# Expert weight ring widened from 22 to 23 slots, the last slot in three pieces, with one gather buffer fewer

A Trainium2 kernel in raw Bass, reviewed for correctness before it was run.

## The reference

~~~python
import numpy as np
import jax
import jax.numpy as jnp
def _softmax(x, axis=-1):
    return jax.nn.softmax(x, axis=axis)
def _gelu(x):
    return jax.nn.gelu(x, approximate=True)
def _silu(x):
    return jax.nn.silu(x)
def _sigmoid(x):
    return jax.nn.sigmoid(x)
def _layernorm(x, axis=-1, eps=1e-05):
    m = jnp.mean(x, axis=axis, keepdims=True)
    v = jnp.var(x, axis=axis, keepdims=True)
    return (x - m) / jnp.sqrt(v + eps)
def _scatter_add(tgt, idx, src, axis=0):
    return tgt.at[idx].add(src)
def _segment_sum(src, seg, n):
    return jax.ops.segment_sum(src, seg, n)
kernel_name = 'mk_gps_d1_gnn_r8_c30f04'
def setup_inputs(seed: int=0):
    np.random.seed(seed)
    _w = jnp.asarray
    def _rec_inputs():
        import jax
        import jax.numpy as jnp
        _gk = jax.random.key(seed)
        x = -0.0002117 + 1 * jax.random.normal(jax.random.fold_in(_gk, 1), (1250, 512), jnp.float32)
        src = jax.random.randint(jax.random.fold_in(_gk, 2), (20000,), 0, 1250, jnp.int32)
        dst = jnp.minimum((1250 * jax.random.uniform(jax.random.fold_in(_gk, 3), (20000,)) ** 2.0).astype(jnp.int32), 9999)
        _o = jnp.argsort(dst, stable=True)
        src = src[_o]
        dst = dst[_o]
        return (x, src, dst)
    x, src, dst = _rec_inputs()
    def _L0_gnn_setup():
        import jax, jax.numpy as jnp
        import numpy as np
        BN_EPS = 1e-05
        def batch_norm(h, gamma, beta):
            mu = jnp.mean(h, axis=0)
            var = jnp.var(h, axis=0)
            return (h - mu) * jax.lax.rsqrt(var + BN_EPS) * gamma + beta
        key = jax.random.key(seed)
        ks = jax.random.split(key, 6)
        N, E, dim = (6250, 200000, 512)
        hidden = dim * 2
        x = jax.random.normal(ks[0], (N, dim), dtype=jnp.float32)
        edge_index = jax.random.randint(ks[1], (2, E), 0, N, dtype=jnp.int64)
        s1 = 1.0 / np.sqrt(dim)
        s2 = 1.0 / np.sqrt(hidden)
        return {'x': x, 'edge_index': edge_index, 'eps': jnp.float32(0.0), 'W1': jax.random.uniform(ks[2], (dim, hidden), jnp.float32, -s1, s1), 'b1': jnp.zeros((hidden,), jnp.float32), 'g1': jnp.ones((hidden,), jnp.float32), 'be1': jnp.zeros((hidden,), jnp.float32), 'W2': jax.random.uniform(ks[3], (hidden, dim), jnp.float32, -s2, s2), 'b2': jnp.zeros((dim,), jnp.float32), 'g2': jnp.ones((dim,), jnp.float32), 'be2': jnp.zeros((dim,), jnp.float32)}
    _L0_gnn_all = _L0_gnn_setup()
    _L0_gnn_in = {k: v for k, v in _L0_gnn_all.items() if k in ('eps', 'W1', 'b1', 'g1', 'be1', 'W2', 'b2', 'g2', 'be2')}
    del _L0_gnn_all
    def _L0_mix_setup():
        import jax, jax.numpy as jnp
        import numpy as np
        B, S, DM = (4, 1024, 512)
        H = 8
        D = DM // H
        def _feature_map(t):
            return jax.nn.elu(t) + 1.0
        key = jax.random.key(seed)
        ks = jax.random.split(key, 9)
        s = 1.0 / np.sqrt(DM)
        x = jax.random.normal(ks[0], (B, S, DM), dtype=jnp.float32)
        Wq = jax.random.normal(ks[1], (DM, DM), dtype=jnp.float32) * s
        bq = jnp.zeros((DM,), dtype=jnp.float32)
        Wk = jax.random.normal(ks[2], (DM, DM), dtype=jnp.float32) * s
        bk = jnp.zeros((DM,), dtype=jnp.float32)
        Wv = jax.random.normal(ks[3], (DM, DM), dtype=jnp.float32) * s
        bv = jnp.zeros((DM,), dtype=jnp.float32)
        Wp = jax.random.normal(ks[4], (DM, DM), dtype=jnp.float32) * s
        bp = jnp.zeros((DM,), dtype=jnp.float32)
        return {'x': x, 'Wq': Wq, 'bq': bq, 'Wk': Wk, 'bk': bk, 'Wv': Wv, 'bv': bv, 'Wp': Wp, 'bp': bp}
    _L0_mix_all = _L0_mix_setup()
    _L0_mix_in = {k: v for k, v in _L0_mix_all.items() if k in ('Wq', 'bq', 'Wk', 'bk', 'Wv', 'bv', 'Wp', 'bp')}
    del _L0_mix_all
    def _L0_ffn_setup():
        import jax, jax.numpy as jnp
        import numpy as np
        K_ACTIVE = 2
        CAP_FACTOR = 4
        def _route(x, hash_proj, k):
            logits = jnp.einsum('td,hde->hte', x, hash_proj)
            cand = jnp.argmax(logits, axis=-1)
            scores = jnp.take_along_axis(logits, cand[..., None], axis=-1)[..., 0]
            cand_t = cand.T
            scores_t = scores.T
            top_s, top_i = jax.lax.top_k(scores_t, k)
            sel = jnp.take_along_axis(cand_t, top_i, axis=1)
            return sel
        def _moe(x, sel, W1, W2):
            T, d = x.shape
            E = W1.shape[0]
            k = sel.shape[1]
            C = CAP_FACTOR * T * k // E
            se = sel.reshape(-1)
            oh = jax.nn.one_hot(se, E, dtype=jnp.int32)
            pos = jnp.take_along_axis(jnp.cumsum(oh, axis=0) - 1, se[:, None], axis=1)[:, 0]
            keep = pos < C
            posc = jnp.where(keep, pos, 0)
            xr = jnp.repeat(x, k, axis=0)
            xr = jnp.where(keep[:, None], xr, 0.0)
            buf = jnp.zeros((E, C, d), x.dtype).at[se, posc].add(xr)
            h = jax.nn.gelu(jnp.einsum('ecd,edf->ecf', buf, W1), approximate=False)
            y = jnp.einsum('ecf,efd->ecd', h, W2)
            out = y[se, posc] * keep[:, None].astype(x.dtype)
            return out.reshape(T, k, d)
        key = jax.random.key(seed)
        k1, k2, k3, k4 = jax.random.split(key, 4)
        B, S, D, F, E, H = (4, 256, 512, 256, 64, 4)
        hidden_states = jax.random.normal(k1, (B, S, D), dtype=jnp.float32)
        hash_proj = jax.random.normal(k2, (H, D, E), dtype=jnp.float32)
        W1 = jax.random.normal(k3, (E, D, F), dtype=jnp.float32) * (1.0 / np.sqrt(D))
        W2 = jax.random.normal(k4, (E, F, D), dtype=jnp.float32) * (1.0 / np.sqrt(F))
        return {'hidden_states': hidden_states, 'hash_proj': hash_proj, 'W1': W1, 'W2': W2}
    _L0_ffn_all = _L0_ffn_setup()
    _L0_ffn_in = {k: v for k, v in _L0_ffn_all.items() if k in ('hash_proj', 'W1', 'W2')}
    del _L0_ffn_all
    return {'x': x, 'src': src, 'dst': dst, 'L0_gnn_eps': _L0_gnn_in['eps'], 'L0_gnn_W1': _L0_gnn_in['W1'], 'L0_gnn_b1': _L0_gnn_in['b1'], 'L0_gnn_g1': _L0_gnn_in['g1'], 'L0_gnn_be1': _L0_gnn_in['be1'], 'L0_gnn_W2': _L0_gnn_in['W2'], 'L0_gnn_b2': _L0_gnn_in['b2'], 'L0_gnn_g2': _L0_gnn_in['g2'], 'L0_gnn_be2': _L0_gnn_in['be2'], 'L0_mix_Wq': _L0_mix_in['Wq'], 'L0_mix_bq': _L0_mix_in['bq'], 'L0_mix_Wk': _L0_mix_in['Wk'], 'L0_mix_bk': _L0_mix_in['bk'], 'L0_mix_Wv': _L0_mix_in['Wv'], 'L0_mix_bv': _L0_mix_in['bv'], 'L0_mix_Wp': _L0_mix_in['Wp'], 'L0_mix_bp': _L0_mix_in['bp'], 'L0_ffn_hash_proj': _L0_ffn_in['hash_proj'], 'L0_ffn_W1': _L0_ffn_in['W1'], 'L0_ffn_W2': _L0_ffn_in['W2']}
def reference(x, src, dst, L0_gnn_eps, L0_gnn_W1, L0_gnn_b1, L0_gnn_g1, L0_gnn_be1, L0_gnn_W2, L0_gnn_b2, L0_gnn_g2, L0_gnn_be2, L0_mix_Wq, L0_mix_bq, L0_mix_Wk, L0_mix_bk, L0_mix_Wv, L0_mix_bv, L0_mix_Wp, L0_mix_bp, L0_ffn_hash_proj, L0_ffn_W1, L0_ffn_W2):
    import jax
    import jax.numpy as jnp
    def _L0_gnn_ref(x, edge_index, eps, W1, b1, g1, be1, W2, b2, g2, be2):
        import jax, jax.numpy as jnp
        import numpy as np
        BN_EPS = 1e-05
        def batch_norm(h, gamma, beta):
            mu = jnp.mean(h, axis=0)
            var = jnp.var(h, axis=0)
            return (h - mu) * jax.lax.rsqrt(var + BN_EPS) * gamma + beta
        N = x.shape[0]
        src, dst = (edge_index[0], edge_index[1])
        agg = jax.ops.segment_sum(x[src], dst, num_segments=N)
        h = (1.0 + eps) * x + agg
        h = jax.nn.relu(batch_norm(h @ W1 + b1, g1, be1))
        h = h @ W2 + b2
        h = jax.nn.relu(batch_norm(h, g2, be2))
        return x + h
    def _L0_mix_ref(x, Wq, bq, Wk, bk, Wv, bv, Wp, bp):
        import jax, jax.numpy as jnp
        import numpy as np
        B, S, DM = (4, 1024, 512)
        H = 8
        D = DM // H
        def _feature_map(t):
            return jax.nn.elu(t) + 1.0
        b, s, _ = x.shape
        q = _feature_map(x @ Wq + bq).reshape(b, s, H, D)
        k = _feature_map(x @ Wk + bk).reshape(b, s, H, D)
        v = (x @ Wv + bv).reshape(b, s, H, D)
        kv = jnp.einsum('bshd,bshe->bhde', k, v)
        z = 1.0 / jnp.einsum('bshd,bhd->bsh', q, k.sum(axis=1))
        out = jnp.einsum('bshd,bhde,bsh->bshe', q, kv, z)
        out = out.reshape(b, s, H * D)
        return out @ Wp + bp
    def _L0_ffn_ref(hidden_states, hash_proj, W1, W2):
        import jax, jax.numpy as jnp
        import numpy as np
        K_ACTIVE = 2
        CAP_FACTOR = 4
        def _route(x, hash_proj, k):
            logits = jnp.einsum('td,hde->hte', x, hash_proj)
            cand = jnp.argmax(logits, axis=-1)
            scores = jnp.take_along_axis(logits, cand[..., None], axis=-1)[..., 0]
            cand_t = cand.T
            scores_t = scores.T
            top_s, top_i = jax.lax.top_k(scores_t, k)
            sel = jnp.take_along_axis(cand_t, top_i, axis=1)
            return sel
        def _moe(x, sel, W1, W2):
            T, d = x.shape
            E = W1.shape[0]
            k = sel.shape[1]
            C = CAP_FACTOR * T * k // E
            se = sel.reshape(-1)
            oh = jax.nn.one_hot(se, E, dtype=jnp.int32)
            pos = jnp.take_along_axis(jnp.cumsum(oh, axis=0) - 1, se[:, None], axis=1)[:, 0]
            keep = pos < C
            posc = jnp.where(keep, pos, 0)
            xr = jnp.repeat(x, k, axis=0)
            xr = jnp.where(keep[:, None], xr, 0.0)
            buf = jnp.zeros((E, C, d), x.dtype).at[se, posc].add(xr)
            h = jax.nn.gelu(jnp.einsum('ecd,edf->ecf', buf, W1), approximate=False)
            y = jnp.einsum('ecf,efd->ecd', h, W2)
            out = y[se, posc] * keep[:, None].astype(x.dtype)
            return out.reshape(T, k, d)
        B, S, D = hidden_states.shape
        x = hidden_states.reshape(B * S, D)
        sel = _route(x, hash_proj, K_ACTIVE)
        expert_outputs = _moe(x, sel, W1, W2)
        out = expert_outputs.mean(axis=1)
        return out.reshape(B, S, D)
    edge_index = jnp.stack([src, dst])
    xn = _layernorm(x, axis=-1)
    x = x + _L0_gnn_ref(xn, edge_index, L0_gnn_eps, L0_gnn_W1, L0_gnn_b1, L0_gnn_g1, L0_gnn_be1, L0_gnn_W2, L0_gnn_b2, L0_gnn_g2, L0_gnn_be2) + _L0_mix_ref(xn[None], L0_mix_Wq, L0_mix_bq, L0_mix_Wk, L0_mix_bk, L0_mix_Wv, L0_mix_bv, L0_mix_Wp, L0_mix_bp)[0]
    x = x + _L0_ffn_ref(_layernorm(x, axis=-1)[None], L0_ffn_hash_proj, L0_ffn_W1, L0_ffn_W2)[0]
    return x
_drawn_inputs = setup_inputs
def setup_inputs(seed=0):
    import zlib
    import numpy as np
    out = dict(_drawn_inputs(seed))
    spreads = {'L0_gnn_b1': (0.0, 2.0),
     'L0_gnn_g1': (1.0, 0.2),
     'L0_gnn_be1': (0.0, 0.1),
     'L0_gnn_b2': (0.0, 2.0),
     'L0_gnn_g2': (1.0, 0.2),
     'L0_gnn_be2': (0.0, 0.1),
     'L0_mix_bq': (0.0, 2.0),
     'L0_mix_bk': (0.0, 2.0),
     'L0_mix_bv': (0.0, 0.1),
     'L0_mix_bp': (0.0, 0.1)}
    factors = {'L0_mix_Wq': 12.218, 'L0_mix_Wk': 3.862}
    for name, (base, spread) in spreads.items():
        noise = np.random.default_rng([zlib.crc32(name.encode()), seed]).standard_normal(out[name].shape)
        drawn = base * np.exp(spread * noise) if base else spread * noise
        out[name] = jnp.asarray(drawn.astype(out[name].dtype))
    for name, factor in factors.items():
        out[name] = (out[name] * factor).astype(out[name].dtype)
    return out
~~~

## The kernel before

This version passed the check below.

Parts that the change does not touch are left out, as marked.

~~~python
import concourse.bass as bass
from concourse import mybir
from contextlib import ExitStack
import math
F32 = mybir.dt.float32
I32 = mybir.dt.int32
U32 = mybir.dt.uint32
BF16 = mybir.dt.bfloat16
F16 = mybir.dt.float16
F32R = mybir.dt.float32r
ALU = mybir.AluOpType
ACT = mybir.ActivationFunctionType
AX = mybir.AxisListType
N = 1250
NT = 10
D = 512
HID = 1024
NE = 20000
ET = 157
WIN = 28
WMAX, KSLOT = 44, 960
OHG = 4
SPREAD = 15
BATCH = [(0, 1), (1, 3), (3, 6), (6, 10)]
ROOTS = 2
NEWTON = 14
NX, NY = 6, 4
CH = [(0, 418), (418, 416), (834, 416)]
NEXP = 64
CAP = 156
FILL = 13
def rows(i):
    return min(128, N - 128 * i)
def window(t, m):
    a, b = 128 * t, min(128 * (t + m), NE)
    sigma = math.sqrt(128 * m) * N * max(a + b, 256) / (NE * NE)
    return 2 * math.ceil((N * (b * b - a * a) / (NE * NE) + 2 + 6 * sigma) / 2)
def edge_groups():
    best, pick = [0.0] * (ET + 1), [None] * ET
    for t in reversed(range(ET)):
        for m in range(1, min(4, ET - t) + 1):
            w = window(t, m)
            work = m * (33 + w) + 2 * (16 + w) + (best[t + m])
            if w <= WMAX and 5 * m * w <= KSLOT // 2 and (pick[t] is None or work < best[t]):
                best[t], pick[t] = work, (t, m, w)
    out, t = [], 0
    while t < ET:
        out.append(pick[t])
        t += pick[t][1]
    return out
GRP = edge_groups()
NG = len(GRP)
def front_schedule():
    due = []
    def at(t, *step):
        due.append((t, len(due), step))
    begin, pair, unit, turn = 12.0, 6.0, 2.7, 1.5
    spent = 0
    at(11.2, "prep", 0)
# ... lines 60 to 69 left out
    for q, (a, b) in enumerate(BATCH):
        at(8.3 + 1.7 * (b - 1) + 0.5, "sq" if q < ROOTS else "nwt", q)
        at(8.3 + 1.7 * (b - 1) + (0.9 if q < ROOTS else 5.0), "rr", q)
    for i in range(NT):
        k = begin + pair * i
        xt = k - (3.0 if i else 1.5)
        at(xt - 1.2, "xn", i)
        at(xt, "xt", i)
# ... lines 78 to 84 left out
        at(k + pair / 2 + 3.2, "xh", i)
    done = begin + pair * (NT + 0.95)
    at(done + 0.1, "ks")
    at(done + 0.2, "gts")
# ... lines 89 to 134 left out
LATE = 3
GROUPS = [(0, 4), (4, 8), (8, NT)]
XAT_AFTER = [[], [0], [1, 2], [3]]
ARGMAX = [(0, 3), (3, 5), (5, 7), (7, 9), (9, NT)]
# ... lines 139 to 218 left out
def gnn_mix_moe(nc, x_in, edg_in, chk_in, wcol_in, low_in, w1g, w2g, wqkvp, hp_in, vec_in, brow_in, cst_in, we_in, out):
    xn_d = nc.dram_tensor("xn_rows", [N, D], F32, kind="Internal").ap()
    xx_d = nc.dram_tensor("xx_rows", [N, D], F32, kind="Internal").ap()
    y_d = nc.dram_tensor("y_rows", [2 * N, D], F32, kind="Internal").ap()
    with ExitStack() as ctx:
        def sb(name, shape, dt=F32):
            return ctx.enter_context(nc.sbuf_tensor(name, shape, dt))
        def sem(name):
            return ctx.enter_context(nc.semaphore("s_" + name))
        mm, transpose = nc.tensor.matmul, nc.tensor.transpose
        V, A, G = nc.vector, nc.scalar, nc.gpsimd
        SPLIT, END = 20240, 44204
        cuts = [0, 5000, 10000, SPLIT, 27896, 32896, 36992, END]
        with ExitStack() as names:
            ROUND = [names.enter_context(nc.sbuf_tensor(f"ROUND_{q}", [128, cuts[q + 1] - cuts[q]], F32R))
                     for q in range(len(cuts) - 1)]
        BIG1 = sb("BIG1", [128, SPLIT])
        BIG2 = sb("BIG2", [128, END - SPLIT])
        def big(first, size):
            return BIG1[:, first:first + size] if first < SPLIT else BIG2[:, first - SPLIT:first - SPLIT + size]
        def rounded(first, size):
            q = max(k for k in range(len(ROUND)) if cuts[k] <= first)
            return ROUND[q][:, first - cuts[q]:first - cuts[q] + size]
        def by(ap, k):
            return ap.rearrange("p (k n) -> p k n", k=k)
        XA = sb("XA", [128, NT, D])
        CST = sb("CST", [128, 743])
        VEC = sb("VEC", [128, 45])
        XG4 = sb("XG4", [128, D])
        KSUM = sb("KSUM", [128, D])
        KVB = sb("KVB", [128, 4, 128])
        KSB = sb("KSB", [128, 4, 128])
        EXTRA = sb("EXTRA", [128, 4096])
        KS32 = by(EXTRA[:, 2048:2176], 4)
        EDG = by(EXTRA[:, 2176:2176 + 2 * ET].bitcast(I32), 2)
        LOROW = sb("LOROW", [1, NG], I32)
        FLAG = sb("FLAG", [1, 4])
        FLAGI = sb("FLAGI", [1, 4], I32)
        EST = sb("EST", [128, 4])
        DC = sb("DC", [128, 2])
        IC = sb("IC", [128, 2], I32)
        ST = sb("ST", [128, NT, 6])
        MV = sb("MV", [128, NT, 2])
        RR = sb("RR", [128, NT])
        NM = sb("NM", [128, NT])
        RP1 = sb("RP1", [128, NT])
        BST = sb("BST", [128, 2, 3, 6])
        BMV = sb("BMV", [128, 2, 8])
        NEG1 = sb("NEG1", [128, 1])
        BQ1 = sb("BQ1", [128, 4])
        OPE = sb("OPE", [128, 1])
        EPS = sb("EPS", [128, 1])
        TRIB = sb("TRIB", [128, 128], BF16)
        ONEB = sb("ONEB", [128, 128], BF16)
        TIDX = sb("TIDX", [128, 32], I32)
        SCIDX = sb("SCIDX", [128, 32], I32)
        PS = ctx.enter_context(nc.psum_tensor("PS", [128, 8, 512], F32))
        IDN = CST[:, 0:128]
        TRI = CST[:, 128:256]
        IOTA = CST[:, 256:544]
        BD = CST[:, 544:672]
        VAL = CST[:, 672:682]
        AID = CST[:, 682:702]
        ONE = CST[:, 742:743]
# ... lines 283 to 286 left out
        XT, HTL, HTH = by(big(XT0, 5000), 4), by(rounded(XT0, 5000), 4), by(rounded(XT0 + 5000, 5000), 4)
        HTHf = HTH.bitcast(F32)
        XN, XNL, XNH = by(big(XN0, 5120), NT), by(rounded(XN0, 5120), NT), by(rounded(XN0 + 5120, 5120), NT)
        XNHf, XNLf = XNH.bitcast(F32), XNL.bitcast(F32)
        AT16 = by(big(AT0, 6250).bitcast(F16), NT)
        ATR = [rounded(AT0 + 6400 + 418 * s, 418) for s in range(3)]
        QT = by(big(QT0, 5000), 4)
        QZL, QZH = by(rounded(QT0, 5000), 4), by(rounded(RW0, 5000), 4)
        QZHf = QZH.bitcast(F32)
        GTS = by(big(KK0, 2048), 4)
        TMP = by(big(TM0, 2048), 4)
        WV = by(big(TM0, 2048), 4)
        WK, WQ = by(big(RW0, 2048), 4), by(big(RW0 + 2048, 2048), 4)
        PHI = [TMP[:, 0, :], TMP[:, 2, :], big(KK0, 512), big(KK0 + 512, 512)]
        BK, BP = big(BR0, 512), KSB[:, :, :].rearrange("p r e -> p (r e)")
        KEYOH = by(big(XT0 + 5000, OHG * KSLOT // 2).bitcast(F16), OHG)
        SRCOH = big(XT0 + 7240, OHG * 256).bitcast(F16).rearrange("p (g m w) -> p g m w", g=OHG, m=4)
        KEYF, SMF, NSM = (big(XT0 + 8264 + ET * q, ET) for q in range(3))
        IOTA16 = big(XT0 + 5000 + OHG * KSLOT // 2, NT * WMAX // 2).bitcast(F16)
        DIF = by(big(XT0 + 8884, 512).bitcast(F16), 8)
        WP = by(big(OH0, 2048), 4)
        CHK, WCOL = by(big(QT0 + 4100, 2 * ET).bitcast(I32), 2), big(QT0 + 4100 + 3 * ET, ET)
        NWV = by(big(QT0 + 4900, 16), 4)
        SELB = big(XT0 + 9868, 128)
        KBI, REL, ORD = (big(XT0 + 9396 + ET * q, ET) for q in range(3))
        FRWi = big(QT0 + 4100 + 2 * ET, ET)[0:1, :].bitcast(I32)
        ZR = [XG4[:, 0:418], KVB[:, :, :].rearrange("p r e -> p (r e)")[:, 0:418], XG4[:, 0:418]]
        ML, MH = by(rounded(AT0, 2048), 4), by(rounded(AT0 + 2048, 2048), 4)
# ... lines 315 to 325 left out
        HPX = by(big(XT0 + 5000, 1028), 4)
        HP = HPX[:, :, 0:256]
        ZERO = KVB[:, :, :].rearrange("p r e -> p (r e)")
        XNF = XN
        GXW = big(TM0, 512)
        OHW = big(TM0 + 512, 256)
        IOTAW = IOTA[:, 0:250]
        TM2 = by(big(41088, 2048), 4)
        RB = big(43136, 1024)
        RT = big(XT0, 4608)
        LG = big(41232, 2560).rearrange("p (a e) -> p a e", a=4 * NT)
        WIN1, WIN2 = (big(43792 + 160 * q, 160).rearrange("p (i a b) -> p i a b", i=NT, a=4) for q in range(2))
        IOTB, REV = big(44112, 32).bitcast(BF16), big(44144, 32).bitcast(BF16)
        AHL = big(44176, 20).bitcast(BF16)
        AHI, ALO = AHL[:, 0:20], AHL[:, 20:40]
        S1 = big(18316, 1924)
        off = [0]
        def scr(n):
            off[0] += n
            return S1[:, off[0] - n:off[0]]
        IOTAQ = scr(64).bitcast(F16)
        BEFORE = scr(16).rearrange("p (a b) -> p a b", a=4)
        SAME = scr(20)
        MX, IR, RANK = scr(40), scr(40), scr(40)
        PICK = scr(80).rearrange("p (i k h) -> p i k h", i=NT, k=2)
        REST = scr(20)
        SEL = scr(10).bitcast(BF16)
        SELI, ODDI = scr(20).bitcast(I32), scr(20).bitcast(I32)
        ODD, SIGN, BASE, PAIR = scr(20), scr(20), scr(20), scr(20)
        RAW, POSf, QS = scr(20), scr(20), scr(20)
        NM2, RSTD, VHX, SQX = scr(NT), scr(32), scr(32), scr(32)
        BSX = scr(12).rearrange("p (j a) -> p j a", j=2)
        MVX = scr(4).rearrange("p (j a) -> p j a", j=2)
        SHX, NWT = scr(2).bitcast(I32), scr(2)
        FIRST = scr(1)
        QP = scr(10).bitcast(F16)
        OHS = scr(320).bitcast(BF16).rearrange("p (i e) -> p i e", i=NT)
        EQB = scr(768).bitcast(BF16).rearrange("p (a e) -> p a e", e=NEXP)
        OHE = RT[:, 0:640].bitcast(BF16).rearrange("p (i k e) -> p i k e", i=NT, k=2)
        PRD = RT[:, 640:1920].rearrange("p (i k e) -> p i k e", i=NT, k=2)
        LQ = RT[:, 1920:3200].bitcast(BF16).rearrange("p (a q) -> p a q", a=20)
        RP, RPH, RPL = (RT[:, 3200 + 320 * q:3520 + 320 * q].bitcast(BF16).rearrange("p (a r) -> p a r", a=20)
                        for q in range(3))
        VIDX = RT[:, 4200:4264].rearrange("p (a r) -> p a r", a=2)
        XG = [TM2[:, 0, :], TM2[:, 1, :], TM2[:, 2, :], XG4[:, :], big(4608, D), big(5120, D)]
        HG = S1[:, 900:1412].rearrange("p (s d) -> p s d", s=2)
        SQUARE = S1[:, 1412:1924]
        HT = TM2[:, 3, :].rearrange("p (s d) -> p s d", s=2)
        XTT = [a[:, :, :].rearrange("p r e -> p (r e)") for a in (KSB, KVB)]
        YS = [RB[:, 0:512], RB[:, 512:1024], KSUM[:, :], big(4096, D)]
        YL = big(20240, 10240).rearrange("p (i a d) -> p i a d", i=NT, a=2)
        HOT = by(rounded(KK0, 1250 * LATE), LATE)
        YHI, YLO = (by(rounded(36992 + 512 * LATE * q, 512 * LATE), LATE) for q in range(2))
        LTK, LTQ = big(36992 + 1024 * LATE, LATE), by(big(36992 + 1025 * LATE, 5 * LATE), LATE)
        yv = y_d.rearrange("(t a) d -> t a d", a=2)
        ring = [big(q, 2048) for q in [6028, 8076, 14220, 16268, *W2AT, *range(20240, 30481, 2048), 10124, 12172]]
        ring += [XA[:, 4 * q:4 * q + 4, :].rearrange("p i d -> p (i d)") for q in range(2)]
        ring += [big(0, 2048), big(2048, 2048)]
        ring += [EXTRA[:, 2048 * q:2048 * q + 2048] for q in range(2)]
        NR = len(ring)
        NPR = (NR + 1) // 2
        SPLIT_W = range(NR, NR + 6)
        def loads(e):
            return 2 if e in SPLIT_W else 1
        def landed(r):
            return 16 * sum(loads(e) for q in range(r % NPR, r + 1, NPR) for e in (2 * q, 2 * q + 1))
        order = front_schedule()
        plan = bank_plan(order)
        ro = expert_order()
        def at_of(key):
            return plan[key][0]
        full = [sem(f"full{b}") for b in range(8)]
        moved = [sem(f"moved{b}") for b in range(8)]
        sd_row = [sem(f"d_row{i}") for i in range(NT)]
        sd_edg, sd_cst, sd_vec, sd_brow, sd_w1, sd_hp, sd_yz, sd_out = (
            sem("d_" + n) for n in ("edg", "cst", "vec", "brow", "w1", "hp", "yz", "out"))
        sd_w2 = [sem(f"d_w2{q}") for q in range(2)]
        sd_w = {n: sem("d_w" + n) for n in "kvqp"}
        sd_we = [sem(f"d_we{q}") for q in range(NPR)]
        sd_half, sd_xal = sem("d_half"), sem("d_xal")
        sd_xx = [sem(f"d_xx{g}") for g in range(len(GROUPS))]
        sd_xg = [sem(f"d_xg{q}") for q in range(NX)]
        sd_ys = [sem(f"d_ys{q}") for q in range(NY)]
        (s_pool, s_key, s_dif, s_oh, s_soa, s_sod, s_koh, s_st, s_sq, s_rr, s_xn, s_xh, s_xl, s_res0, s_ke,
         s_phi, s_ksum, s_g, s_ope, s_qe, s_q, s_atr, s_agg, s_hth, s_htl, s_qz, s_qzl,
         s_kvt, s_mh) = (
            sem(n) for n in ("pool", "key", "dif", "oh", "soa", "sod", "koh", "st", "sq", "rr", "xn", "xh", "xl", "res0",
                             "ke", "phi", "ksum", "g", "ope", "qe", "q", "atr",
                             "agg", "hth", "htl", "qz", "qzl", "kvt", "mh"))
        s_hot, s_xz, s_nwt = sem("hot"), sem("xz"), sem("nwt")
        (s_link, s_w1h, s_w1s, s_w2s, s_nv, s_ns, s_nb, s_relu, s_h1h, s_h1s, s_xst, s_rstd, s_nm, s_sel, s_par, s_lgz, s_ohs, s_lq,
         s_tidx, s_res, s_most) = (
            sem(n) for n in ("link", "w1h", "w1s", "w2s", "nv", "ns", "nb", "relu", "h1h", "h1s", "xst", "rstd", "nm", "sel",
                             "par", "lgz", "ohs", "lq", "tidx", "res", "most"))
        fu = {n: sem("fu_" + n) for n in
              ("load", "idx", "w", "row", "xt", "xc", "up", "gelu", "down", "yc", "sc", "xg", "ys", "hid", "dve", "tab", "end", "nrm", "fin", "drop", "dy")}
        ra = {n: sem("ra_" + n) for n in ("one", "sum", "end", "x", "t", "u", "s")}
        ra.update({n: fu[n] for n in ("idx", "row", "dve")})
        M2 = CAP - 64
        EX = big(20240, 2048)
# ... lines 426 to 431 left out
        XRAW = big(26660, D)[0:M2, :]
        DROP, DIDX = big(27172, 20), big(27192, 20).bitcast(I32)
        IT, IS = big(26640, 1)[0:M2, :].bitcast(I32), big(26641, 1)[0:M2, :].bitcast(I32)
        DSTC, SRCC = EDG[:, 1, :], EDG[:, 0, :]
        NKEY = {"key": 1, "bad": 2, "flag": 3}
        TILES = [0] + [t + m for t, m, _ in GRP]
        SRC_ON_ACT = [g % 3 != 0 for g in range(NG)]
        def stored(sems, last, n):
            return [(sems[q % n], 16 * (q // n + 1)) for q in range(max(0, last - n + 1), last + 1)]
        LAST = [(31 - LATE - q) // NY + 1 for q in range(NY)]
        def conv_free(j):
            if j % NT == NT - 1:
                b, use = plan["agg", j // NT][3]
                return full[b], use
            return s_agg, (j // NT) * (NT - 1) + j % NT + 1
        def end_of_experts(eng):
            b, use = at_of(("down", 31))
# ... lines 449 to 451 left out
        def tensor(pe):
            def products(o, ah, al, bh, bl, first, last):
                mm(o, ah, bh, start=first, stop=False)
                mm(o, ah, bl, start=False, stop=False)
# ... lines 456 to 711 left out
            for step in ro:
# ... lines 713 to 715 left out
                if kind == "tr":
                    pe.wait_ge(sd_xg[r % NX], 16 * (r // NX + 1))
                    for k in range(4):
                        ins = transpose(PS[:, b, 128 * k:128 * k + 128], XG[r % NX][:, 128 * k:128 * k + 128], IDN)
                elif kind == "up":
                    bt, ut = at_of(("tr", r))
                    pe.wait_ge(moved[bt], ut)
                    if r == 31:
                        pe.wait_ge(sd_half, 32)
                    else:
                        pe.wait_ge(sd_we[r % NPR], landed(r))
                    for k in range(4):
                        for j in range(2):
                            buf = ring[(2 * r + j) % NR]
                            ins = mm(PS[64 * j:64 * j + 64, b, 0:256], XTT[s][:, 128 * k + 64 * j:128 * k + 64 * j + 64],
                                     buf[:, 256 * k:256 * k + 256], start=(k == 0), stop=(k == 3))
                elif kind == "hid":
                    bu, uu = at_of(("up", r))
                    pe.wait_ge(moved[bu], uu)
                    for f2 in range(2):
                        ins = transpose(PS[:, b, 128 * f2:128 * f2 + 128], HG[:, s, 128 * f2:128 * f2 + 128], IDN)
                else:
                    bh, uh = at_of(("hid", r))
                    pe.wait_ge(moved[bh], uh)
                    if r == 31:
                        pe.wait_ge(sd_we[r % NPR], landed(r))
                    for f2 in range(2):
                        for j in range(2):
                            buf = ring[(2 * r + j) % NR]
                            ins = mm(PS[64 * j:64 * j + 64, b, :], HT[:, s, 128 * f2 + 64 * j:128 * f2 + 64 * j + 64],
                                     buf[:, 1024 + 512 * f2:1024 + 512 * f2 + 512], start=(f2 == 0), stop=(f2 == 1))
                ins.then_inc(full[b], 1)
            pe.wait_ge(s_res, 1)
            most = pe.value_load(FLAGI[0:1, 1:2], min_val=0, max_val=2 * N)
            with pe.If(most >= 64):
                end_of_experts(pe)
                full_pe(pe)
            for i in range(NT + 1):
                for j, ts in ((i, range(LATE - 1)), (i - 1, range(LATE - 1, LATE))):
                    if 0 <= j < NT:
                        n, (b, use) = rows(j), at_of(("fin", j))
                        for t in ts:
                            if t == 0 and j < 8:
                                pe.wait_ge(moved[b], use - 1)
                            elif t == 0:
                                pe.wait_ge(s_res, 1 + j - 8 + 1)
                            if j == 0:
                                pe.wait_ge(s_hot, t + 1)
                                bd, ud = at_of(("down", 32 - LATE + t))
                                pe.wait_ge(moved[bd], ud)
                            mm(PS[0:n, b, :], HOT[:, t, 128 * j:128 * j + n], YHI[:, t, :], start=(t == 0), stop=False)
# ... lines 767 to 770 left out
        def vector(dve):
# ... lines 772 to 781 left out
            for step in order:
                kind = step[0]
                if kind == "prep" and step[1] == 0:
                    dve.wait_ge(sd_edg, 48)
                    V.tensor_scalar(KBIi, SRCC, 7, None, ALU.arith_shift_right)
# ... lines 787 to 964 left out
            def residual(i):
                n, (b, use) = rows(i), at_of(("p", i))
                dve.wait_ge(moved[b], use)
                V.scalar_tensor_tensor(XA[0:n, i, :], XA[0:n, i, :], NM[0:n, i:i + 1], BP[0:n, :], ALU.add,
                                       ALU.add).then_inc(s_res0, 1)
            def norm(t, s, m, key, buf, gam, bet):
                for c, (o, w) in enumerate(CH):
                    b, use = at_of((*key, c))
# ... lines 973 to 1000 left out
            def add_x(f):
                for g, (a, e) in enumerate(GROUPS):
                    o, w = 128 * a, min(128 * e, N) - 128 * a
                    b, use = at_of(("xat", f, g))
                    dve.wait_ge(full[b], use)
                    dve.wait_ge(s_relu, 9 + f if f < 3 else 12 + g)
                    V.tensor_tensor(H2[:, f, o:o + w], H2[:, f, o:o + w], PS[:, b, 0:w], ALU.add).then_inc(moved[b], 1)
            V.tensor_copy(TRIB[:, :], TRI).then_inc(s_ohs, 1)
# ... lines 1009 to 1121 left out
            for step in eviction_order():
# ... lines 1123 to 1131 left out
                elif kind == "down":
                    dve.wait_ge(full[b], use)
                    t = r - (32 - LATE)
                    if r >= NY:
                        dve.wait_ge(sd_ys[r % NY], 16 * min(r // NY, LAST[r % NY]))
                    if t >= 0:
                        link(V.tensor_tensor(YS[r % NY], PS[:, b, :], XG[r % NX], ALU.add))
# ... lines 1139 to 1141 left out
                    else:
                        V.tensor_tensor(YS[r % NY], PS[:, b, :], XG[r % NX], ALU.add).then_inc(moved[b], 1)
                    if r == 31 - 2 * LATE:
                        link(V.tensor_copy(LTK, TIDX[:, 32 - LATE:32]))
# ... lines 1146 to 1159 left out
            for i in range(NT + 1):
# ... lines 1161 to 1166 left out
                if i > 0:
                    n, (b, use) = rows(i - 1), at_of(("fin", i - 1))
                    y = YL[0:n, i - 1, 0, :]
                    dve.wait_ge(full[b], use)
                    dve.wait_ge(s_link, done[0] - (1 if i < NT else 0))
                    V.scalar_tensor_tensor(y, y, 0.5, PS[0:n, b, :], ALU.mult, ALU.add).then_inc(s_res, 1)
        def scalar(act):
# ... lines 1174 to 1181 left out
            for step in order:
# ... lines 1183 to 1271 left out
                elif kind == "w1h":
# ... lines 1273 to 1275 left out
                    A.copy(W1H[:, t, :], W1[:, t, :]).then_inc(s_w1h, 1)
            def norm(t, m, buf):
                act.wait_ge(s_nv, t + 1)
                A.activation(m[:, 3:4], m[:, 2:3], ACT.Sqrt).then_inc(s_ns, 1)
                act.wait_ge(s_nb, t + 1)
                for a, e in GROUPS if t == 11 else [(0, NT)]:
                    part = buf[:, 128 * a:min(128 * e, N)]
                    A.activation(part, part, ACT.Relu, bias=m[:, 7:8], scale=m[:, 5:6]).then_inc(s_relu, 1)
            for t in range(8):
                for c, (o, w) in enumerate(CH):
# ... lines 1286 to 1302 left out
            for step in route_order():
# ... lines 1304 to 1311 left out
                elif kind == "xac":
                    i, n, (b, use) = step[1], rows(step[1]), at_of(("rt", step[1]))
                    act.wait_ge(full[b], use)
                    act.wait_ge(s_nm, NT)
                    A.activation(XA[0:n, i, :], PS[0:n, b, :], ACT.Identity, bias=NM[0:n, i:i + 1]).then_inc(moved[b], 1)
                    act.wait_ge(moved[b], use)
                    act.dma_start(xx_d[128 * i:128 * i + n, :], XA[0:n, i, :]).then_inc(sd_xx[i // 4], 16)
            A.activation(FIRST, EPS[:, 0:1], ACT.Gelu)
            def squares(r):
                act.wait_ge(sd_xg[r % NX], 16 * (r // NX + 1))
                if r:
                    act.wait_ge(s_xst, r)
                A.activation(SQUARE, XG[r % NX], ACT.Square, accum_out=SQX[:, r:r + 1]).then_inc(s_xst, 1)
            for step in [ro[0], ro[2], ro[1], *ro[3:]]:
                kind, r, (b, use) = step[0], step[1], at_of(step)
# ... lines 1327 to 1354 left out
            for g, (i, e) in enumerate(GROUPS):
                act.wait_ge(sd_xx[g], 16 * (e - i))
            act.wait_ge(sd_yz, 16 * 20)
            act.wait_ge(sd_out, 16 * NT)
        def gpsimd(pool):
# ... lines 1360 to 1401 left out
            G.memset(ZERO, 0.0).then_inc(s_pool, 1)
            G.memset(XG4[:, 128:512], 0.0)
            G.memset(XG4[:, 0:128], 1.0 / D).then_inc(s_pool, 1)
            b, use = at_of(("h1", 7, 2))
            pool.wait_ge(full[b], use)
            G.memset(HPX[:, :, 256:257], -1.0 / D).then_inc(s_pool, 1)
            def gather_pair(r):
                G.indirect_dma_start(out=XG[r % NX], out_offset=None, in_=xx_d[:, :],
                                     in_offset=bass.IndirectOffsetOnAxis(ap=TIDX[:, r:r + 1], axis=0),
                                     bounds_check=N - 1, oob_is_err=False).then_inc(sd_xg[r % NX], 16)
            def scatter_pair(r):
                b, use = at_of(("down", r))
                pool.wait_ge(moved[b], use)
                G.indirect_dma_start(out=y_d[:, :], out_offset=bass.IndirectOffsetOnAxis(ap=SCIDX[:, r:r + 1], axis=0),
                                     in_=YS[r % NY], in_offset=None, bounds_check=2 * N - 1,
                                     oob_is_err=False).then_inc(sd_ys[r % NY], 16)
            step = [0]
            def chain(ins):
# ... lines 1420 to 1431 left out
            for g, (i, e) in enumerate(GROUPS):
                pool.wait_ge(sd_xx[g], 16 * (e - i))
            b, use = at_of("slots")
            pool.wait_ge(full[b], use)
            for r in range(NX):
                gather_pair(r)
            b, use = at_of("slots")
            pool.wait_ge(moved[b], use)
            pool.wait_ge(sd_yz, 16 * 20)
            for r in range(32):
                if r + NX < 32:
                    b, use = at_of(("down", r))
                    pool.wait_ge(moved[b], use)
                    late = r + NX - (32 - LATE)
                    if late >= 0:
                        G.memset(XG[r % NX], 0.0).then_inc(s_xz, 1)
                        pool.wait_ge(s_xz, late + 1)
                    gather_pair(r + NX)
                if r != 1 and r - 1 <= 31 - LATE:
                    scatter_pair(max(r - 1, 0))
            pool.wait_ge(s_res, 1)
            most = pool.value_load(FLAGI[0:1, 1:2], min_val=0, max_val=2 * N)
            with pool.If(most >= 64):
                end_of_experts(pool)
                full_pool(pool)
        def sync(sp):
            def load_expert(e):
                sp.dma_start(ring[e % NR], we_in[e]).then_inc(sd_we[e // 2 % NPR], 16)
            def load_half(e, h):
                sem = sd_half if e >= 62 and h == 0 else sd_we[e // 2 % NPR]
                sp.dma_start(ring[e % NR][:, 1024 * h:1024 * h + 1024], we_in[e][:, 1024 * h:1024 * h + 1024]).then_inc(sem, 16)
            sp.dma_start(EDG[:, :, :], edg_in.rearrange("p (a t) -> p a t", a=2)).then_inc(sd_edg, 16)
            sp.dma_start(WCOL, wcol_in[:, :]).then_inc(sd_edg, 16)
            sp.dma_start(CHK[:, 0:2, :], chk_in.rearrange("p (a t) -> p a t", a=2)).then_inc(sd_edg, 16)
            for i in range(NT):
                n = rows(i)
                sp.dma_start(XA[0:n, i, :], x_in[128 * i:128 * i + n, :]).then_inc(sd_row[i], 16)
                if i == 2:
                    sp.dma_start(LOROW[:, :], low_in[:, 0:NG]).then_inc(sd_edg, 16)
                    sp.dma_start(FRWi, low_in[:, NG:NG + ET]).then_inc(sd_edg, 16)
# ... lines 1472 to 1475 left out
                sp.wait_ge(full[b], use)
            far = sp.value_load(FLAGI[0:1, 0:1], min_val=0, max_val=2000)
            with sp.If(far >= WIN):
                wide_sp(sp)
            sp.dma_start(big(XN0, 4096), w1g[:, :]).then_inc(sd_w1, 16)
            b, use = at_of(("kvt",))
            sp.wait_ge(full[b], use)
            for t in range(4):
                if t == 2:
                    for e in range(NR - 2, NR):
                        load_expert(e)
                    b, use = at_of(("p", NT - 1))
                    sp.wait_ge(full[b], use)
                sp.dma_start(W2[t], w2g.rearrange("(k p) (t n) -> t p k n", p=128, t=4)[t]).then_inc(sd_w2[t // 2], 16)
            sp.wait_ge(s_pool, 5)
            for i in range(20):
                n = min(128, 2 * N - 128 * i)
                sp.dma_start(y_d[128 * i:128 * i + n, :], ZERO[0:n, :]).then_inc(sd_yz, 16)
            b, use = at_of(("h1", 7, 2))
            sp.wait_ge(full[b], use)
            sp.dma_start(HP, hp_in.rearrange("(k p) n -> p k n", p=128)).then_inc(sd_hp, 16)
            for e in range(4):
                load_expert(e)
            for t in range(4):
                b, use = at_of(("h2", t, 2))
                sp.wait_ge(full[b], use)
                load_expert(4 + t)
            for e in range(8, NR - 6):
                load_expert(e)
            for q in range(2):
                sp.wait_ge(sd_xx[q], 64)
                load_expert(NR - 6 + q)
            sp.wait_ge(sd_xg[0], 16)
            for e in range(NR - 4, NR - 2):
                load_expert(e)
            for e in range(NR, 62, 2):
                pair = (e - NR) // 2
                if e in SPLIT_W:
                    b, use = at_of(("up", pair))
                    sp.wait_ge(full[b], use)
                    load_half(e, 0)
                    load_half(e + 1, 0)
                b, use = at_of(("down", pair))
                sp.wait_ge(full[b], use)
                if e in SPLIT_W:
                    load_half(e, 1)
                    load_half(e + 1, 1)
                else:
                    load_expert(e)
                    load_expert(e + 1)
            b, use = at_of(("down", (62 - NR) // 2))
            sp.wait_ge(full[b], use)
            for h in range(2):
                for e in range(62, 64):
                    load_half(e, h)
            sp.wait_ge(s_res, 1)
            most = sp.value_load(FLAGI[0:1, 1:2], min_val=0, max_val=2 * N)
            with sp.If(most >= 64):
                end_of_experts(sp)
                full_sp(sp)
            for sm, value in stored(sd_ys, 31 - LATE, NY):
                sp.wait_ge(sm, value)
            for i in range(NT):
# ... lines 1539 to 1613 left out
        def full_dve(eng):
# ... lines 1615 to 1637 left out
            with eng.Fori(0, NEXP) as e:
# ... lines 1639 to 1645 left out
                n[0] = 0
                link(V.bn_stats(BSX[0:M2, 0, :], XG[0][0:M2, :]))
                link(V.bn_aggr(MVX[0:M2, 0, :], BSX[0:M2, 0, :]))
                v, y, sh, t = VHX[0:M2, 0:1], RSTD[0:M2, 0:1], SHX[0:M2, 0:1], NWT[0:M2, 0:1]
# ... lines 1650 to 1652 left out
                for q in range(3):
                    link(V.tensor_tensor(t, y, y, ALU.mult))
                    link(V.tensor_tensor(t, t, v, ALU.mult))
                    link(V.scalar_tensor_tensor(y, t, 1.5, y, ALU.subtract, ALU.mult))
                link(V.tensor_copy(XRAW, XG[0][0:M2, :]))
                eng.sem_clear(fu["dve"])
                V.tensor_scalar(XG[0][0:M2, :], XG[0][0:M2, :], y, None, ALU.mult).then_inc(fu["nrm"], 1)
                take(eng, "xt", 1)
                V.tensor_copy(XTT[0][:, :].rearrange("p (k n) -> p k n", k=4)[:, :, 0:M2],
                              PS[:, 0, :].rearrange("p (k n) -> p k n", k=4)[:, :, 0:M2]).then_inc(fu["xc"], 1)
                take(eng, "down", 1)
                V.tensor_tensor(YS[0][0:M2, :], PS[0:M2, 4, :], XRAW, ALU.add).then_inc(fu["yc"], 1)
                take(eng, "sc", 1)
            V.memset(DC[:, 0:1], 0.0).then_inc(fu["fin"], 1)
            V.memset(DC[:, 1:2], 0.0).then_inc(fu["end"], 1)
        def full_pool(eng):
            eng.wait_ge(fu["drop"], 1)
            eng.wait_ge(sd_xal, 32)
            for q in range(20):
                n = rows(q // 2)
                if q >= 8:
                    eng.wait_ge(fu["dy"], 16 * (q - 7))
                G.indirect_dma_start(out=y_d[:, :], out_offset=bass.IndirectOffsetOnAxis(ap=DIDX[0:n, q:q + 1], axis=0),
                                     in_=XA[0:n, q // 2, :], in_offset=None, bounds_check=2 * N - 1,
                                     oob_is_err=False).then_inc(fu["dy"], 16)
            with eng.Fori(0, NEXP):
                take(eng, "idx", 1)
                G.indirect_dma_start(out=XG[0][0:M2, :], out_offset=None, in_=xx_d[:, :],
                                     in_offset=bass.IndirectOffsetOnAxis(ap=IT, axis=0)).then_inc(fu["xg"], 16)
                eng.drain().then_inc(fu["row"], 1)
                take(eng, "yc", 1)
                G.indirect_dma_start(out=y_d[:, :], out_offset=bass.IndirectOffsetOnAxis(ap=IS, axis=0),
                                     in_=YS[0][0:M2, :], in_offset=None, bounds_check=2 * N - 1,
                                     oob_is_err=False).then_inc(fu["ys"], 16)
                eng.drain().then_inc(fu["sc"], 1)
        def full_sp(eng):
            for q in range(2):
                eng.dma_start(XA[:, 4 * q:4 * q + 4, :],
                              xx_d[512 * q:512 * q + 512, :].rearrange("(i p) d -> p i d", p=128)).then_inc(sd_xal, 16)
            with eng.Fori(0, NEXP) as e:
                take(eng, "load", 1)
                eng.dma_start(EX[:, :], we_in[bass.ds(e, 1), :, :].rearrange("a p n -> (a p) n")).then_inc(fu["w"], 16)
            take(eng, "end", 1)
            eng.wait_ge(fu["dy"], 16 * 20)
        def full_act(eng):
            with eng.Fori(0, NEXP):
                take(eng, "gelu", 1)
                A.activation(HT[:, 0, 0:2 * M2], PS[:, 2, 0:2 * M2], ACT.Gelu).then_inc(fu["hid"], 1)
        def full_pe(eng):
# ... lines 1702 to 1705 left out
            with eng.Fori(0, NEXP):
                take(eng, "nrm", 1)
                for k in range(4):
                    last = nc.tensor.transpose(PS[:, 0, 128 * k:128 * k + M2], XG[0][0:M2, 128 * k:128 * k + 128],
                                               IDN[0:M2, 0:M2])
                last.then_inc(fu["xt"], 1)
                take(eng, "xc", 1)
                take(eng, "w", 16)
                for f2 in range(2):
                    for k in range(4):
                        last = mm(PS[:, 2, M2 * f2:M2 * f2 + M2], EX[:, 256 * k + 128 * f2:256 * k + 128 * f2 + 128],
                                  XTT[0][:, 128 * k:128 * k + M2], start=(k == 0), stop=(k == 3))
                last.then_inc(fu["gelu"], 1)
                take(eng, "hid", 1)
                for f2 in range(2):
                    last = mm(PS[0:M2, 4, :], HT[:, 0, M2 * f2:M2 * f2 + M2],
                              EX[:, 1024 + 512 * f2:1024 + 512 * f2 + 512], start=(f2 == 0), stop=(f2 == 1))
                last.then_inc(fu["down"], 1)
            eng.wait_ge(fu["fin"], 1)
        block = ctx.enter_context(nc.Block())
# ... lines 1726 to 1730 left out
def constants(np):
# ... lines 1732 to 1739 left out
    for i in range(NT):
        c[:, 672 + i] = 64 - 1000 * ((128 * i + p) >= N)
        for k in range(2):
# ... lines 1743 to 1745 left out
            c[:, 722 + 2 * i + k] = v % 16
    return c
def kernel(**inputs):
    import numpy as np
# ... lines 1750 to 1787 left out
    for name, a in arrays.items():
        a = np.ascontiguousarray(a)
        ins[f"in_{name}"] = a
        args.append(nc.dram_tensor(f"in_{name}", a.shape, _mybir.dt.from_np(a.dtype), kind="ExternalInput").ap())
    out = nc.dram_tensor("out_0", (N, D), _mybir.dt.float32, kind="ExternalOutput").ap()
# ... lines 1793 to 1796 left out
~~~

## The change

The change prefetches one more expert's weights. It gives up the sixth row-gather buffer and joins that space to a free gap in BIG2 and to the last two tiles of `XA`, which together form a 23rd slot reached through `weights()`. The load counts, the startup order and the tail loads are restated for an odd ring length. The overflow path now reloads `XA` tiles 8 and 9, because the new slot overwrites them.

~~~diff
--- before.py
+++ after.py
@@ -23,9 +23,9 @@
 SPREAD = 15
 BATCH = [(0, 1), (1, 3), (3, 6), (6, 10)]
 ROOTS = 2
 NEWTON = 14
-NX, NY = 6, 4
+NX, NY = 5, 4
 CH = [(0, 418), (418, 416), (834, 416)]
 NEXP = 64
 CAP = 156
 FILL = 13
@@ -366,9 +366,9 @@
         LQ = RT[:, 1920:3200].bitcast(BF16).rearrange("p (a q) -> p a q", a=20)
         RP, RPH, RPL = (RT[:, 3200 + 320 * q:3520 + 320 * q].bitcast(BF16).rearrange("p (a r) -> p a r", a=20)
                         for q in range(3))
         VIDX = RT[:, 4200:4264].rearrange("p (a r) -> p a r", a=2)
-        XG = [TM2[:, 0, :], TM2[:, 1, :], TM2[:, 2, :], XG4[:, :], big(4608, D), big(5120, D)]
+        XG = [TM2[:, 0, :], TM2[:, 1, :], TM2[:, 2, :], XG4[:, :], big(4608, D)]
         HG = S1[:, 900:1412].rearrange("p (s d) -> p s d", s=2)
         SQUARE = S1[:, 1412:1924]
         HT = TM2[:, 3, :].rearrange("p (s d) -> p s d", s=2)
         XTT = [a[:, :, :].rearrange("p r e -> p (r e)") for a in (KSB, KVB)]
@@ -381,13 +381,19 @@
         ring = [big(q, 2048) for q in [6028, 8076, 14220, 16268, *W2AT, *range(20240, 30481, 2048), 10124, 12172]]
         ring += [XA[:, 4 * q:4 * q + 4, :].rearrange("p i d -> p (i d)") for q in range(2)]
         ring += [big(0, 2048), big(2048, 2048)]
         ring += [EXTRA[:, 2048 * q:2048 * q + 2048] for q in range(2)]
-        NR = len(ring)
+        PARTED = [(big(5120, 768), 0), (big(32528, 256), 768), (XA[:, 8:10, :].rearrange("p i d -> p (i d)"), 1024)]
+        NR = len(ring) + 1
         NPR = (NR + 1) // 2
         SPLIT_W = range(NR, NR + 6)
+        def weights(e, first, size):
+            if e % NR < NR - 1:
+                return ring[e % NR][:, first:first + size]
+            part, begin = [p for p in PARTED if p[1] <= first][-1]
+            return part[:, first - begin:first - begin + size]
         def loads(e):
-            return 2 if e in SPLIT_W else 1
+            return 2 if e in SPLIT_W else len(PARTED) if e % NR == NR - 1 else 1
         def landed(r):
             return 16 * sum(loads(e) for q in range(r % NPR, r + 1, NPR) for e in (2 * q, 2 * q + 1))
         order = front_schedule()
         plan = bank_plan(order)
@@ -725,11 +731,10 @@
                     else:
                         pe.wait_ge(sd_we[r % NPR], landed(r))
                     for k in range(4):
                         for j in range(2):
-                            buf = ring[(2 * r + j) % NR]
                             ins = mm(PS[64 * j:64 * j + 64, b, 0:256], XTT[s][:, 128 * k + 64 * j:128 * k + 64 * j + 64],
-                                     buf[:, 256 * k:256 * k + 256], start=(k == 0), stop=(k == 3))
+                                     weights(2 * r + j, 256 * k, 256), start=(k == 0), stop=(k == 3))
                 elif kind == "hid":
                     bu, uu = at_of(("up", r))
                     pe.wait_ge(moved[bu], uu)
                     for f2 in range(2):
@@ -740,11 +745,10 @@
                     if r == 31:
                         pe.wait_ge(sd_we[r % NPR], landed(r))
                     for f2 in range(2):
                         for j in range(2):
-                            buf = ring[(2 * r + j) % NR]
                             ins = mm(PS[64 * j:64 * j + 64, b, :], HT[:, s, 128 * f2 + 64 * j:128 * f2 + 64 * j + 64],
-                                     buf[:, 1024 + 512 * f2:1024 + 512 * f2 + 512], start=(f2 == 0), stop=(f2 == 1))
+                                     weights(2 * r + j, 1024 + 512 * f2, 512), start=(f2 == 0), stop=(f2 == 1))
                 ins.then_inc(full[b], 1)
             pe.wait_ge(s_res, 1)
             most = pe.value_load(FLAGI[0:1, 1:2], min_val=0, max_val=2 * N)
             with pe.If(most >= 64):
@@ -1455,12 +1459,16 @@
                 end_of_experts(pool)
                 full_pool(pool)
         def sync(sp):
             def load_expert(e):
-                sp.dma_start(ring[e % NR], we_in[e]).then_inc(sd_we[e // 2 % NPR], 16)
+                if e % NR < NR - 1:
+                    sp.dma_start(ring[e % NR], we_in[e]).then_inc(sd_we[e // 2 % NPR], 16)
+                else:
+                    for part, begin in PARTED:
+                        sp.dma_start(part, we_in[e][:, begin:begin + part.shape[1]]).then_inc(sd_we[e // 2 % NPR], 16)
             def load_half(e, h):
-                sem = sd_half if e >= 62 and h == 0 else sd_we[e // 2 % NPR]
-                sp.dma_start(ring[e % NR][:, 1024 * h:1024 * h + 1024], we_in[e][:, 1024 * h:1024 * h + 1024]).then_inc(sem, 16)
+                landing = sd_half if e >= 62 and h == 0 else sd_we[e // 2 % NPR]
+                sp.dma_start(weights(e, 1024 * h, 1024), we_in[e][:, 1024 * h:1024 * h + 1024]).then_inc(landing, 16)
             sp.dma_start(EDG[:, :, :], edg_in.rearrange("p (a t) -> p a t", a=2)).then_inc(sd_edg, 16)
             sp.dma_start(WCOL, wcol_in[:, :]).then_inc(sd_edg, 16)
             sp.dma_start(CHK[:, 0:2, :], chk_in.rearrange("p (a t) -> p a t", a=2)).then_inc(sd_edg, 16)
             for i in range(NT):
@@ -1481,9 +1489,9 @@
             b, use = at_of(("kvt",))
             sp.wait_ge(full[b], use)
             for t in range(4):
                 if t == 2:
-                    for e in range(NR - 2, NR):
+                    for e in (20, 21):
                         load_expert(e)
                     b, use = at_of(("p", NT - 1))
                     sp.wait_ge(full[b], use)
                 sp.dma_start(W2[t], w2g.rearrange("(k p) (t n) -> t p k n", p=128, t=4)[t]).then_inc(sd_w2[t // 2], 16)
@@ -1499,17 +1507,19 @@
             for t in range(4):
                 b, use = at_of(("h2", t, 2))
                 sp.wait_ge(full[b], use)
                 load_expert(4 + t)
-            for e in range(8, NR - 6):
+            for e in range(8, 16):
                 load_expert(e)
             for q in range(2):
                 sp.wait_ge(sd_xx[q], 64)
-                load_expert(NR - 6 + q)
+                load_expert(16 + q)
             sp.wait_ge(sd_xg[0], 16)
-            for e in range(NR - 4, NR - 2):
+            for e in (18, 19, 22):
+                if e == 22:
+                    sp.wait_ge(sd_xx[2], 32)
                 load_expert(e)
-            for e in range(NR, 62, 2):
+            for e in range(NR, 61, 2):
                 pair = (e - NR) // 2
                 if e in SPLIT_W:
                     b, use = at_of(("up", pair))
                     sp.wait_ge(full[b], use)
@@ -1522,11 +1532,16 @@
                     load_half(e + 1, 1)
                 else:
                     load_expert(e)
                     load_expert(e + 1)
-            b, use = at_of(("down", (62 - NR) // 2))
+            b, use = at_of(("down", (61 - NR) // 2))
             sp.wait_ge(full[b], use)
-            for h in range(2):
+            load_expert(61)
+            load_half(62, 0)
+            b, use = at_of(("down", (63 - NR) // 2))
+            sp.wait_ge(full[b], use)
+            load_half(63, 0)
+            for h in range(1, 2):
                 for e in range(62, 64):
                     load_half(e, h)
             sp.wait_ge(s_res, 1)
             most = sp.value_load(FLAGI[0:1, 1:2], min_val=0, max_val=2 * N)
@@ -1666,9 +1681,9 @@
             V.memset(DC[:, 0:1], 0.0).then_inc(fu["fin"], 1)
             V.memset(DC[:, 1:2], 0.0).then_inc(fu["end"], 1)
         def full_pool(eng):
             eng.wait_ge(fu["drop"], 1)
-            eng.wait_ge(sd_xal, 32)
+            eng.wait_ge(sd_xal, 64)
             for q in range(20):
                 n = rows(q // 2)
                 if q >= 8:
                     eng.wait_ge(fu["dy"], 16 * (q - 7))
@@ -1688,8 +1703,10 @@
         def full_sp(eng):
             for q in range(2):
                 eng.dma_start(XA[:, 4 * q:4 * q + 4, :],
                               xx_d[512 * q:512 * q + 512, :].rearrange("(i p) d -> p i d", p=128)).then_inc(sd_xal, 16)
+            for i in (8, 9):
+                eng.dma_start(XA[0:rows(i), i, :], xx_d[128 * i:128 * i + rows(i), :]).then_inc(sd_xal, 16)
             with eng.Fori(0, NEXP) as e:
                 take(eng, "load", 1)
                 eng.dma_start(EX[:, :], we_in[bass.ds(e, 1), :, :].rearrange("a p n -> (a p) n")).then_inc(fu["w"], 16)
             take(eng, "end", 1)
~~~

## The check

The check is the build for the chip, then a run in the instruction-level simulator with its race detector on. The run must end, and the outputs must be finite and agree with the reference within bounds. The ways it can end:

A. it passes
B. a data race: two accesses to the same memory (SBUF, PSUM or DRAM) that nothing orders, a PSUM bank conflict among them
C. a semaphore race: a wait that different increments can meet, or an increment or clear that is not ordered with a wait and can change what the wait sees
D. deadlock or hang: instructions wait on each other for ever, whether the build finds the cycle, the simulator stops, or the run times out
E. NaN or inf turns up in an output or on the way
F. wrong values: finite, but they differ from the reference by more than the check allows
G. a read of memory that was never written or still holds another tile's data, or an access out of bounds
H. the build refuses the kernel: no space, an operand or instruction that the hardware rules do not allow, or a check of the builder such as low-precision accumulation
I. the chip stops the program with an error

## The review, before the run

**Ring arithmetic.** The old list has 22 entries, so `NR` is now 23 and `NPR` 12. In the reload loop, `e = 23 + 2j` and `e + 1` replace experts `2j` and `2j + 1`. Both belong to pair j, which is the `down` waited for, so this is safe. In the tail, 61 and 62 replace 38 and 39 (pair 19), and 63 replaces 40 (pair 20). Both waits match.

**Weight semaphores.**
- Pair 11 is expert 22 (3 loads) plus 23 (2 halves), so `landed(11)` is 80 and 80 arrives.
- Pair 22 shares its semaphore with pair 10. The loads are 1+1+1+3, so 96 on both sides.
- Pair 31 counts 14, 15, 38, 39 and two second halves, again 96. `sd_half` gets 32.
- Loads for pair q+12 are issued only after `up(q)` has passed its wait, so no increment arrives early.

**Parted slot.**
- The pieces cover 0..768, 768..1024 and 1024..2048. No 256- or 512-wide matmul slice straddles a boundary, and half loads never touch slot 22.
- 5120..5888 overlaps `HPX`, but `sd_xg[0]` follows the slots matmul, and so the hash matmuls.
- 32528..32784 is the gap after the ring.
- `XA` 8:10 waits for `sd_xx[2] >= 32`, which is two stores.

**Gathers with NX = 5.** Gather r+5 follows `down(r)`. `late` is 0..2 for r = 24..26. The two XTT buffers suggest `tr` runs about two pairs ahead, so five buffers should not deadlock.

**Overflow path.** Four loads meet `sd_xal, 64`.

**Ring memory reused at the tail.** This deserves the least trust. Moving from 22 to 23 slots shifts which expert is last in each slot, by two on the third lap. The late-phase aliases are unchanged.

`YL = big(20240, 10240)` covers slots 8..12. The sync engine waits for `stored(sd_ys, 31 - LATE, NY)`, which is scatters through pair 28, and the loop that follows presumably loads `YL`.
- With 22 slots these held experts 52..56 last, pairs 26..28, exactly covered by that wait.
- With 23 slots they hold 54..58. Slot 12, at 28432..30480, holds expert 58 of pair 29.
- Pair 29 is one of the `LATE` pairs and is never scattered, so no `sd_ys` count covers its matmuls.
- `YL` tiles 8 and 9 land on slot 12. Tile 9 (29456..30480) is expert 58's second-layer half, which `down(29)` reads.
- `down(28)` being evicted and scattered does not show that `down(29)` has read its weights. No visible line orders that DMA write against the PE read.

The second collision is `LTK`, at 40064. The free space left for the four `W2AT` buffers is 32896..41088, which makes slot 7 39040..41088.
- Its last expert was 51 (pair 25). It is now 53 (pair 26).
- `if r == 31 - 2 * LATE` writes `LTK` right after the eviction of pair 25.
- `LTK` falls at offset 1024 of slot 7, the start of expert 53's second matrix, which `down(26)` reads later. `LTQ` lies just behind it.
- If the hidden eviction order happens to place this write before the read, row indices replace weights and the values are wrong. Otherwise it is another unordered write and read.

The old waits were tight for 22 slots, and the diff moves neither. The omitted lines could hold a wait on `down(29)`, but the old layout did not need one. Even if the `LTK` write is ordered and only corrupts values, the race detector should stop at `YL` before outputs are compared.

**Numerics and build.** Matmul shapes and dtypes are unchanged. There is one more weight semaphore and one fewer gather semaphore, and no new allocation.

Chances: A 9%, B 68%, C 3%, D 3%, E 1%, F 13%, G 1%, H 1%, I 1%.

Forecast: B

## The result

The version failed with a data race.

~~~text
RaceCondition: Single-core race (core 0)
WRITE(BIG2) without proper synchronization with prior op READ(BIG2) which is PE instruction #2078, but this WRITE is only synchronized with PE instructions through #2063. The current op is SDMA packets on HWDGE queue of SP (qSPDynamicHW) engines 0,1,2,3,4,5,6,7,8,9,10,11,12,13 (#127 on engine 0).
Prior Instruction I-8209 :  PE Matmult wait:S[s_moved7]>=29 out=[dt.float32@PS_set+2560:[[4096, 64], [1, 512]]] in=[dt.float32@BIG2_set+9216:[[23964, 128], [1, 512]], dt.float32@BIG2_set+22640:[[23964, 128], [1, 64]]] start_tensor_calc=True stop_tensor_calc=False tile_size=(128, 64) tile_position=(0, 0) 
Current Instruction I-300 :  SP DMACopy out=[dt.float32@BIG2_set+9216:[[23964, 98], [1, 1024]]] in=[dt.float32@y_rows_set+1179648:[[1024, 98], [1, 1024]]] queue=qSPDynamicHW mode=Copy oob_is_err=True cce_op=AluOpType.bypass single_packet=False ant_dge_precooked=True  update:S[s_d_row9]+=16
~~~

## The repair

A later version passed the same check. Against the failing version:

~~~diff
--- before.py
+++ after.py
@@ -370,21 +370,22 @@
         XG = [TM2[:, 0, :], TM2[:, 1, :], TM2[:, 2, :], XG4[:, :], big(4608, D)]
         HG = S1[:, 900:1412].rearrange("p (s d) -> p s d", s=2)
         SQUARE = S1[:, 1412:1924]
         HT = TM2[:, 3, :].rearrange("p (s d) -> p s d", s=2)
         XTT = [a[:, :, :].rearrange("p r e -> p (r e)") for a in (KSB, KVB)]
         YS = [RB[:, 0:512], RB[:, 512:1024], KSUM[:, :], big(4096, D)]
         YL = big(20240, 10240).rearrange("p (i a d) -> p i a d", i=NT, a=2)
         HOT = by(rounded(KK0, 1250 * LATE), LATE)
         YHI, YLO = (by(rounded(36992 + 512 * LATE * q, 512 * LATE), LATE) for q in range(2))
-        LTK, LTQ = big(36992 + 1024 * LATE, LATE), by(big(36992 + 1025 * LATE, 5 * LATE), LATE)
+        LTK, LTQ = big(32800, LATE), by(big(32800 + LATE, 5 * LATE), LATE)
         yv = y_d.rearrange("(t a) d -> t a d", a=2)
-        ring = [big(q, 2048) for q in [6028, 8076, 14220, 16268, *W2AT, *range(20240, 30481, 2048), 10124, 12172]]
+        ring = [big(q, 2048) for q in [6028, 8076, 14220, 16268, *W2AT[0:3], 28432, *range(20240, 28431, 2048), W2AT[3], 30480,
+                                       10124, 12172]]
         ring += [XA[:, 4 * q:4 * q + 4, :].rearrange("p i d -> p (i d)") for q in range(2)]
         ring += [big(0, 2048), big(2048, 2048)]
         ring += [EXTRA[:, 2048 * q:2048 * q + 2048] for q in range(2)]
         PARTED = [(big(5120, 768), 0), (big(32528, 256), 768), (XA[:, 8:10, :].rearrange("p i d -> p (i d)"), 1024)]
         NR = len(ring) + 1
         NPR = (NR + 1) // 2
         SPLIT_W = range(NR, NR + 6)
         def weights(e, first, size):
             if e % NR < NR - 1:
~~~

## Why

**The fault.** The change makes `NR` 23 but leaves two things that were tied to 22: where each slot of `ring` lies, and what the sync engine waits for before it loads `YL`.

`YL = big(20240, 10240)` covers columns 20240 to 30480. In the failing version these are ring slots 8 to 12, from `*range(20240, 30481, 2048)`, so slot 12 starts at 28432. The last expert in a slot is the largest e below 64 with e % `NR` equal to the slot.

- With 22 slots, slots 8 to 12 end with experts 52 to 56, which are pairs 26 to 28.
- With 23 slots, they end with experts 54 to 58, which are pairs 27 to 29.

The sync engine waits on `stored(sd_ys, 31 - LATE, NY)`, the scatters of pairs 25 to 28. Scatter 28 waits for the eviction of `down(28)`. That chain covers PE through `down(28)`, not through `down(29)`. Pair 29 is one of the `LATE` pairs and is never scattered, so nothing in the chain says that `down(29)` has read expert 58.

**The message fits number by number.**

- The read starts at BIG2 column 9216, absolute 29456. That is 28432 + 1024, the second matrix in slot 12.
- Its stationary operand is at BIG2 column 22640, absolute 42880, the second half of `HT` (s = 1). With `start_tensor_calc=True` and tile position (0, 0), it is the f2 = 0, j = 0 product of a `down` step.
- The write covers 98 partitions and 1024 columns at the same address. Its source offset is 1179648 = 1152 × 1024 and it signals `s_d_row9`, so it is `YL` tile 9.
- The write is ordered with PE only through #2063, and the read is #2078. The 14 instructions between equal one `tr` (4), one `up` (8) and one `hid` (2). This agrees with #2063 being the last matmul of `down(28)`, but the expert order is not printed.

**The repair.** The new `ring` line removes the reported race. Slot 7 becomes 28432 and slots 8 to 11 stay at 20240 to 26384. Their last experts are 53 to 57, pairs 26 to 28, which the unchanged wait covers. Slot 12, still last used by expert 58, becomes `W2AT[3]`, outside `YL`. This is a cure: the two accesses no longer share bytes.

The `LTK, LTQ` line does not touch the reported bytes. It clears a second overlap. `LTK` stood at 40064. The layout leaves four 2048-column buffers between the parted gap and 41088, so the topmost holds that column. If the hidden `W2AT` is ascending, that buffer is `W2AT[3]`.

- With 22 slots its last expert was 51, pair 25, and `LTK` is written right after the eviction of `down(25)`.
- In the failing version its last expert was 53, pair 26.
- In the repaired ring its last expert is 58, pair 29, so the tables had to leave it.

They move to 32800, above the parted piece that ends at 32784.

**Not settled.** The tool stopped at the `YL` write. Whether the old `LTK` position would have given wrong weights for `down(26)` depends on omitted lines. No run shows either repair line alone.

## On a chip

It could do harm. The Trainium skill's architecture page says engines run in parallel and that unsynchronised access to the same memory is a real hazard, so a tile 9 load that lands before `down(29)` has streamed expert 58 would replace weights with rows of `y_rows` and give wrong values. The load first waits for scatter 28 to complete, so PE may usually be ahead in time; no run on a chip is shown.

## The review in hindsight

The review named the fault and its place before the run, and the message confirms it: tile 9, expert 58, `down(29)`.

The deciding step was to recompute, for each slot under `YL`, which expert occupies it last with 22 and with 23 slots, and to set that against `stored(sd_ys, 31 - LATE, NY)`: "Pair 29 is one of the `LATE` pairs and is never scattered, so no `sd_ys` count covers its matmuls." It went on past the load counts and waits that the diff does restate, all of which agree, to the aliases that the diff leaves alone.

The `LTK` overlap was also found, with the right caution about the hidden eviction order, and the repair moves `LTK`. That it would fail on its own is not shown by the run. No real flaw stands out.

## What to carry to other kernels

When the length of a rotating buffer changes, recompute which item sits last in every slot, then check each later reuse of that memory against it, including reuses and waits that the diff does not touch. A wait that covered the last reader exactly with the old length may stop one item short with the new one. Completion of item k does not show that item k + 1 on the same engine has finished, and items that skip the counted path, like the late pairs here, need a wait that covers them or memory that the unordered access does not touch.
